# Four-direction gated selective state-space scan with local branch and projection

A Trainium2 kernel in raw Bass, and a series of changes to it. Each change is traced through the code, then its result is given.

Each of 8 batches prepares decay tables, walks 32 tiles of 512 pixels (4 directions of 8 tiles) and ends with projection, normalisation and a store. In `run_tiles` the body for t projects blocks for tiles t + 1 and t + 2, runs the four 128-pixel chunks of tile t, and emits the output of tile t - 1. TensorE writes the eight banks of `ps`, ScalarE and VectorE evacuate them, GpSimd finishes sums, and SyncE reloads the weights `wx`, `wz` and `wo`. Counting semaphores order the bodies, with `p_wait` deriving from `P_USES` the previous reader of a shared bank; barriers that count `S["phase"]` in fives separate the phases.

## The inputs

The reference program's inputs, by name, type and shape:

~~~text
x: float32 [8, 128, 64, 64]
L0_conv_pos_proj_w: float32 [128, 128]
L0_conv_local_w: float32 [128, 1, 3, 3]
L0_conv_W_in: float32 [4, 128, 648]
L0_conv_conv_w: float32 [4, 4, 384]
L0_conv_A_log: float32 [4, 8]
L0_conv_dt_bias: float32 [4, 8]
L0_conv_Dp: float32 [4, 8]
L0_conv_norm_w: float32 [4, 256]
L0_conv_W_out: float32 [4, 256, 128]
L0_conv_se_w1: float32 [5, 2]
L0_conv_se_b1: float32 [2]
L0_conv_se_w2: float32 [2, 5]
L0_conv_se_b2: float32 [5]
L0_conv_proj_w: float32 [128, 640]
L0_conv_gn_gamma: float32 [128]
L0_conv_gn_beta: float32 [128]
~~~

## The kernel

This version passes the check below. Parts that the changes do not touch are left out, as marked.

~~~python
from contextlib import ExitStack
import numpy as np
import concourse.bass as bass
from concourse import mybir
F32 = mybir.dt.float32
BF16 = mybir.dt.bfloat16
ALU = mybir.AluOpType
ACT = mybir.ActivationFunctionType
AX_X = mybir.AxisListType.X
BATCH, CH, HEIGHT, WIDTH = 8, 128, 64, 64
PIX = HEIGHT * WIDTH
DIRS = 4
STATE = 64
HEADS, HEAD = 8, 32
INNER = HEADS * HEAD
CONV = INNER + 2 * STATE
XBLK = CONV // 128
TAPS = 4
CHUNK = 128
TILE = 512
CPT = TILE // CHUNK
TPD = PIX // TILE
TILES = DIRS * TPD
NCHUNK = PIX // CHUNK
BRANCHES = 5
GROUP = CH // 8
REP = 4
SPLIT = 3
EPS = 1e-5
C_IDENT, C_TRI, C_LAST, C_GROUP, C_POS = 0, 128, 256, 384, 512
C_SEL, C_NEG, C_FLAG, C_GE1, C_GE2, C_GE0 = 576, 608, 640, 680, 681, 682
C_COLS = 683
V_ALOG, V_DTB, V_DP, V_W1, V_B1, V_W2, V_B2 = 0, 32, 64, 96, 106, 108, 118
V_COLS = 123
# ... lines 35 to 58 left out
def build(nc, a, out):
    ctx = ExitStack()
    with ctx:
        def sb(name, shape, dt=F32):
            return ctx.enter_context(nc.sbuf_tensor(name, shape, dt))
        def sem(name):
            return ctx.enter_context(nc.semaphore(name))
        useq = sb("useq", [128, DIRS * PIX])
        local = sb("local", [128, PIX])
        arena1 = sb("arena1", [128, PIX])
        arena2 = sb("arena2", [128, 3 * (3 + TILE) + 6 * TILE])
        csp = sb("csp", [128, PIX], BF16)
        sel = sb("sel", [128, DIRS * HEADS], BF16)
        ident_b = sb("ident_b", [128, 128], BF16)
        later = sb("later", [128, 128], BF16)
        neg = sb("neg", [128, DIRS * HEADS], BF16)
        const = sb("const", [128, C_COLS])
        vbc = sb("vbc", [128, V_COLS])
        ones = sb("ones", [128, 128])
        dt_tok = sb("dt_tok", [128, DIRS * NCHUNK * HEADS])
        wdt_tok = sb("wdt_tok", [128, DIRS * NCHUNK * HEADS])
        dec_bc = sb("dec_bc", [128, DIRS * NCHUNK * 4])
        wz = sb("wz", [128, INNER])
        sel_e = sb("sel_e", [128, DIRS * INNER], BF16)
        wo_all = sb("wo_all", [128, DIRS * 2 * CH])
        wdt = sb("wdt", [128, DIRS * 32])
        wx = sb("wx", [128, CONV])
        wo = sb("wo", [128, 2 * CH])
        taps = sb("taps", [128, DIRS * XBLK * TAPS])
        lw = sb("lw", [128, 9])
        pw_t = sb("pw_t", [128, BRANCHES * CH])
        posw_t = sb("posw_t", [128, CH])
        pos = sb("pos", [128, 2 * 64])
        gnp = sb("gnp", [128, 2])
        nw_t = sb("nw_t", [128, 8])
        d_col = sb("d_col", [128, DIRS * 2])
        dirpar = sb("dirpar", [128, 2])
        sums = sb("sums", [128, BRANCHES * TPD])
        small = sb("small", [128, 64])
        xs = sb("xs", [128, 2 * CPT * CONV])
        c_low = sb("c_low", [64, 2 * CPT * CHUNK])
        xbg = sb("xbg", [128, 2 * 448])
        xdt = sb("xdt", [128, 2 * INNER])
        xw = sb("xw", [128, 2 * INNER])
        xd = sb("xd", [128, 2 * INNER])
# ... lines 104 to 116 left out
        ps = ctx.enter_context(nc.psum_tensor("ps", [128, 8 * 512], F32))
        def bank(n, lo=0, hi=512):
            return ps[:, 512 * n + lo:512 * n + hi]
        B_PX, B_T, B_D, B_Y, B_PZ, B_S = 0, 1, 2, 4, 6, 7
# ... lines 121 to 123 left out
        RAW = 3 + TILE
# ... lines 125 to 131 left out
        S = {n: sem(n) for n in (
# ... lines 133 to 140 left out
        SETUP_BARS, BATCH_BARS = 7, 17
        def settle(eng):
            eng.sem_inc(S["settled"], 1)
        def barrier(eng, count):
            eng.drain().then_inc(S["phase"], 1)
            eng.wait_ge(S["phase"], 5 * (count + 1))
            settle(eng)
        def bar(eng, b, n):
            barrier(eng, SETUP_BARS + b * BATCH_BARS + n)
        def alive(t):
            return not isinstance(t, int) or 0 <= t < TILES
        def first(t):
            return isinstance(t, int) and t == 0
        def lagged(t, c, lag):
            return (t, c - lag) if c >= lag else (t - 1, c - lag + CPT)
        def tile_no(b, t):
            return b * TILES + t
        def chunk_no(b, t, c):
            return (b * TILES + t) * CPT + c
        def earlier(eng, name, b, t, c, lag):
            if not (first(t) and c < lag):
                eng.wait_ge(S[name], chunk_no(b, t, c) - lag + 1)
        def heads(ap, n=HEAD):
            p, h = ap.shape
            return ap.unsqueeze(2).broadcast_to([p, h, n])
        def by_head(ap):
            return ap.rearrange("p (h d) -> p h d", h=HEADS)
        def table(tab, t, c, n=HEADS):
            ap = tab[:, bass.ds((t * CPT + c) * n, n)]
            return heads(ap)
        P_USES = {B_PX: (("xbc", 1, 0), ("xbc", 2, 0), ("xbc", 0, 1), ("out", 0, -2)),
                  B_PZ: (("z", 0, -1), ("e", 1, -1), ("z", 1, -1), ("e", 0, 0))}
        READ_OUT = {"xbc": ("xbc_evac", XBLK), "out": ("o_evac", 1),
                    "z": ("gate_done", 2), "e": ("ecs_ready", 2)}
        def p_wait(pe, b, i, kind, part=0):
            uses = [u for us in P_USES.values() if (kind, part) in [x[:2] for x in us] for u in us]
            at = [u[:2] for u in uses].index((kind, part))
            for back in range(1, 4 * len(uses)):
                k, body = (at - back) % len(uses), i + (at - back) // len(uses)
                name, part_, lag = uses[k]
                if alive(body + lag):
                    evac, per = READ_OUT[name]
                    pe.wait_ge(S[evac], per * tile_no(b, body + lag) + part_ + 1)
                    return
        RING = 2 * CPT
        def slot(odd, c, lag=0):
            return (CPT * odd + c - lag) % RING
        def xs_of(s):
            return xs[:, s * CONV:s * CONV + CONV].rearrange("p (j t) -> p j t", j=XBLK)
        def c_of(s):
            return c_low[:, s * CHUNK:s * CHUNK + CHUNK]
        def pair_of(ap, c):
            return ap[:, TILE * (c // 2):TILE * (c // 2) + TILE].rearrange("p (m t) -> p m t", m=2)[
                :, :, CHUNK * (c % 2):CHUNK * (c % 2) + CHUNK]
        def two(ap):
            return ap.rearrange("p (m t) -> p m t", m=2)
        def buf(t_, c, w):
            return t_[:, (c % 2) * w:(c % 2) * w + w]
        def run_tiles(eng, b, body):
            for t in range(-2, 4):
                body(eng, b, t, t % 2)
            with eng.Fori(2, TILES // 2 - 1) as u:
                body(eng, b, u * 2, 0)
                body(eng, b, u * 2 + 1, 1)
            for t in range(TILES - 2, TILES + 2):
                body(eng, b, t, t % 2)
        def sp_setup(sp):
            L = S["loaded"]
            sp.dma_start(const[:, :], a["shape_const"]).then_inc(L, 16)
            for name, at, n in (("A_log", V_ALOG, 32), ("dt_bias", V_DTB, 32), ("Dp", V_DP, 32)):
                sp.dma_start(vrow[0:1, at:at + n], a[name].rearrange("(o d) h -> o (d h)", o=1)).then_inc(L, 16)
            for name, at, n in (("se_w1", V_W1, 10), ("se_w2", V_W2, 10)):
                sp.dma_start(vrow[0:1, at:at + n], a[name].rearrange("(o d) h -> o (d h)", o=1)).then_inc(L, 16)
            for name, at, n in (("se_b1", V_B1, 2), ("se_b2", V_B2, 5)):
                sp.dma_start(vrow[0:1, at:at + n], a[name].rearrange("(o d) -> o d", o=1)).then_inc(L, 16)
            w_in = a["W_in"].rearrange("d c n -> c d n")
            sp.dma_start(small[:, 0:32].rearrange("p (d n) -> p d n", d=DIRS),
                         w_in[:, :, INNER + CONV:INNER + CONV + HEADS]).then_inc(L, 16)
            sp.dma_start(wo_all[:, :].rearrange("p (d m o) -> p d m o", d=DIRS, m=2),
                         a["W_out"].rearrange("d (m k) o -> k d m o", m=2)).then_inc(L, 16)
            sp.dma_start(lw[:, :], a["local_w"].rearrange("c u i j -> c (u i j)")).then_inc(L, 16)
            sp.dma_start(gnp[:, 0:1], a["gn_gamma"].rearrange("(c o) -> c o", o=1)).then_inc(L, 16)
            sp.dma_start(gnp[:, 1:2], a["gn_beta"].rearrange("(c o) -> c o", o=1)).then_inc(L, 16)
            sp.dma_start(arena1[:, 0:640], a["proj_w"]).then_inc(L, 16)
            sp.dma_start(arena1[:, 640:768], a["pos_proj_w"]).then_inc(L, 16)
            sp.dma_start(arena1[0:8, 768:896], a["norm_w"].rearrange("d (m k) -> (d m) k", m=2)).then_inc(L, 16)
            sp.dma_start(arena1[0:16, 1024:1024 + CONV], a["conv_w"].rearrange("d k c -> (d k) c")).then_inc(L, 16)
            sp.wait_ge(L, 16 * 17)
            for n in range(SETUP_BARS):
                barrier(sp, n)
        def sp_body(sp, b, t, odd):
            i = t + 1
            if alive(t - 1):
                if not first(t - 1):
                    sp.wait_ge(S["out_ready"], tile_no(b, t - 1))
                    settle(sp)
                sp.dma_start(wo[:, :], wo_all[:, bass.ds((t - 1) // TPD * 2 * CH, 2 * CH)]).then_inc(S["wo_loaded"], 16)
            if alive(i + 1):
                if not first(i + 1):
                    sp.wait_ge(S["xbc_ready"], 3 * tile_no(b, i + 1))
                    settle(sp)
                load_w(sp, i + 1, wx, INNER, INNER + CONV, "wx_loaded")
            if alive(i):
                if not first(i):
                    sp.wait_ge(S["z_ready"], 2 * tile_no(b, i))
                    settle(sp)
                load_w(sp, i, wz, 0, INNER, "wz_loaded")
        def load_w(sp, i, dst, lo, hi, name):
            d = i // TPD
            w = a["W_in"][d, :, lo:hi] if isinstance(d, int) else \
                a["W_in"][bass.ds(d, 1), :, lo:hi].rearrange("d c n -> c (d n)")
            sp.dma_start(dst[:, :], w).then_inc(S[name], 16)
        def sp_program(sp):
            sp_setup(sp)
            with sp.Fori(0, BATCH) as b:
                x_img = a["x"][bass.ds(b, 1)].rearrange("b c h w -> c (b h w)")
                sp.dma_start(seq[:, 0, :], x_img).then_inc(S["x_loaded"], 16)
                sp.wait_ge(S["x_loaded"], 32 * b + 16)
                settle(sp)
                for n in range(15):
                    bar(sp, b, n)
                run_tiles(sp, b, sp_body)
                bar(sp, b, 15)
                sp.dma_start(work2, x_img).then_inc(S["x_loaded"], 16)
                sp.wait_ge(S["x_loaded"], 32 * b + 32)
                out_img = out[bass.ds(b, 1)].rearrange("b c h w -> c (b h w)")
                for q in range(4):
                    sp.wait_ge(S["part_ready"], 4 * b + q + 1)
                    sp.dma_start(out_img[:, q * 1024:(q + 1) * 1024], work2[:, q * 1024:(q + 1) * 1024])\
                        .then_inc(S["stored"], 16)
                sp.wait_ge(S["stored"], 64 * b + 64)
                settle(sp)
                bar(sp, b, 16)
# ... lines 274 to 290 left out
        def pe_prep(pe, b):
# ... lines 292 to 310 left out
            for q in range(2):
                mm.matmul(bank(q), const[:, C_LAST:C_LAST + 128], wdt_tok[:, 512 * q:512 * q + 512],
                          start=True, stop=True)
            for n in range(10, 15):
                bar(pe, b, n)
        def pe_body(pe, b, t, odd):
            mm = nc.tensor
            i = t + 1
            for c in range(CPT):
                if c == 3 and alive(t - 1):
                    pe.wait_ge(S["sq_ready"], CPT * tile_no(b, t))
                    pe.wait_ge(S["xbg_ready"], chunk_no(b, t, 3) if alive(t) else chunk_no(b, t, 0))
                    for j in range(CPT):
                        for m in range(2):
                            last = mm.matmul(bank(B_T, 448 + j, 449 + j),
                                             sq[:, TILE * m + CHUNK * j:TILE * m + CHUNK * j + CHUNK],
                                             ones[:, 0:1], start=(m == 0), stop=(m == 1))
                    last.then_inc(S["ss_ready"], 1)
                if alive(t):
                    chunk_head(pe, b, t, c, slot(odd, c))
                if c == 0 and alive(t - 2):
                    pe.wait_ge(S["r_ready"], tile_no(b, t - 2) + 1)
                    pe.wait_ge(S["s_upd"], chunk_no(b, t, 0) - 1 if alive(t - 1) else chunk_no(b, t - 1, 0))
                    for j in range(CPT):
                        last = mm.matmul(bank(B_S, CHUNK * j, CHUNK * j + CHUNK),
                                         rms[:, j:j + 1].broadcast_to([128, 128]), ident, start=True, stop=True)
                    last.then_inc(S["rbc_mm"], 1)
                tb, cb = lagged(t, c, 1)
                if alive(tb):
                    if c == 0 and alive(t - 2):
                        pe.wait_ge(S["rbc_ready"], tile_no(b, t - 2) + 1)
                    chunk_tail(pe, b, tb, cb, slot(odd, c, 1))
                if c == 0:
                    project_xbc(pe, b, i, 1)
                    project_z(pe, b, i, t, 0)
                if c == 1:
                    project_xbc(pe, b, i, 2)
                    spread_cs(pe, b, i, t, 1)
                if c == 2:
                    project_xbc(pe, b, i + 1, 0)
                    project_z(pe, b, i, t, 1)
                if c == 3:
                    if alive(t - 1):
                        pe.wait_ge(S["wo_loaded"], 16 * tile_no(b, t - 1) + 16)
                        p_wait(pe, b, i, "out")
                        for m in range(2):
                            last = mm.matmul(bank(B_PX), wo[:, 128 * m:128 * m + 128],
                                             ygs[1 - odd][:, TILE * m:TILE * m + TILE],
                                             start=(m == 0), stop=(m == 1))
                        last.then_inc(S["out_ready"], 1)
                    spread_cs(pe, b, i, i, 0)
        def project_xbc(pe, b, i, j):
            if not alive(i):
                return
            n = tile_no(b, i)
            if j == 0:
                pe.wait_ge(S["wx_loaded"], 16 * n + 16)
            p_wait(pe, b, i - 1 if j == 0 else i, "xbc", j)
            nc.tensor.matmul(bank(B_PX), wx[:, 128 * j:128 * j + 128], useq[:, bass.ds(i * TILE, TILE)],
                             start=True, stop=True).then_inc(S["xbc_ready"], 1)
        def project_z(pe, b, i, tile, pair):
            if not alive(tile):
                return
            n = tile_no(b, tile)
            if pair == 0:
                pe.wait_ge(S["wz_loaded"], 16 * n + 16)
            p_wait(pe, b, i, "z", pair)
            for m in range(2):
                last = nc.tensor.matmul(bank(B_PZ, 256 * m, 256 * m + 256), wz[:, 128 * m:128 * m + 128],
                                        useq[:, bass.ds(tile * TILE + 256 * pair, 256)], start=True, stop=True)
            last.then_inc(S["z_ready"], 1)
        def spread_cs(pe, b, i, tile, pair):
            if not alive(tile):
                return
            p_wait(pe, b, i, "e", pair)
            d = tile // TPD
            for m in range(2):
                last = nc.tensor.matmul(bank(B_PZ, 256 * m, 256 * m + 256),
                                        sel_e[:, bass.ds(d * INNER + 128 * m, 128)],
                                        csp[:, bass.ds(tile % TPD * TILE + 256 * pair, 256)],
                                        start=True, stop=True)
            last.then_inc(S["e_ready"], 1)
        def chunk_head(pe, b, t, c, at):
            mm = nc.tensor
            k = chunk_no(b, t, c)
            pe.wait_ge(S["silu_done"], k + 1)
            earlier(pe, "xbg_ready", b, t, c, 1)
            for j in range(2):
                mm.transpose(bank(B_T, 128 * j, 128 * j + 128), xs_of(at)[:, j, :], ident)
            mm.transpose(bank(B_T, 256, 320), xs_of(at)[0:64, 2, :], ident[0:64, 0:64])
            mm.matmul(bank(B_T, 320, 448), xs_of(at)[0:64, 2, :], c_of(at),
                      start=True, stop=True).then_inc(S["tbank_ready"], 1)
            earlier(pe, "l_ready", b, t, c, 1)
            d = t // TPD
            cols = csp[:, bass.ds(t % TPD * TILE + c * CHUNK, CHUNK)]
            for q in range(2):
                for h in range(4):
                    mm.matmul(bank(B_D + q, 128 * h, 128 * h + 128),
                              sel[:, bass.ds(d * HEADS + 4 * q + h, 1)].broadcast_to([128, 128]), cols,
                              start=(h == 0), stop=False, skip_group_check=True)
                mm.matmul(bank(B_D + q), ident_b[:, :], later[:, :].unsqueeze(1).broadcast_to([128, 4, 128]),
                          start=False, stop=False, skip_group_check=True)
                last = mm.matmul(bank(B_D + q), cols,
                                 neg[:, bass.ds(d * HEADS + 4 * q, 4)].unsqueeze(2).broadcast_to([128, 4, 128]),
                                 start=False, stop=True, skip_group_check=True)
            last.then_inc(S["d_ready"], 1)
        def chunk_tail(pe, b, t, c, at):
            mm = nc.tensor
            k = chunk_no(b, t, c)
            pe.wait_ge(S["x_ready"], k + 1)
            earlier(pe, "s_upd", b, t, c, 1)
            for m in range(2):
                last = mm.matmul(bank(B_S, 0, CHUNK)[64 * m:64 * m + 64],
                                 buf(xbg, c, 448)[:, 256:320], buf(xw, c, INNER)[:, 128 * m:128 * m + 128],
                                 start=True, stop=True)
            last.then_inc(S["st_ready"], 1)
            pe.wait_ge(S["m_ready"], k + 1)
            earlier(pe, "ysum_done", b, t, c, 1)
            for h in range(HEADS):
                q = h % 4
                mm.matmul(ps[32 * q:32 * q + 32, 512 * (B_Y + h // 4):512 * (B_Y + h // 4) + CHUNK],
                          buf(xdt, c, INNER)[:, HEAD * h:HEAD * h + HEAD], mix[:, c % 2, h, :],
                          start=True, stop=True)
            mm.matmul(bank(B_Y, 128, 256), buf(st, c, CHUNK)[0:64, :], c_of(at),
                      start=True, stop=True)
            mm.matmul(bank(B_Y + 1, 128, 256), buf(st, c, CHUNK)[64:128, :], xs_of(at)[64:128, 2, :],
                      start=True, stop=True).then_inc(S["b_done"], 1)
        def image_rows(d, q):
            v = seq[:, d, :].rearrange("p (a b) -> p a b", b=64)
# ... lines 440 to 450 left out
        POST = 14
        def step(eng, b, n):
            eng.wait_ge(S["post_step"], POST * b + n)
        def pe_post(pe, b):
            mm = nc.tensor
            bar(pe, b, 15)
            for q in range(TPD):
                o = bank(q % 4).rearrange("p (h w) -> p h w", w=64)
                n = TPD * b + q
                if q >= 4:
                    pe.wait_ge(S["proj_evac"], n - 3)
                for d in range(DIRS):
                    for src, rows, cols in image_rows(d, q):
                        mm.matmul(o[:, rows, cols], pw_t[:, 128 * (d + 1):128 * (d + 2)], src,
                                  start=(d == 0), stop=False, skip_group_check=True)
                mm.matmul(bank(q % 4), pw_t[:, 0:128], local[:, 512 * q:512 * q + 512], start=False, stop=True,
                          skip_group_check=True).then_inc(S["proj_ready"], 1)
            step(pe, b, 1)
            mm.matmul(bank(4, 0, BRANCHES), ones[:, :], small[:, 0:5], start=True, stop=True)\
# ... lines 470 to 477 left out
        def pe_program(pe):
            pe_setup(pe)
            with pe.Fori(0, BATCH) as b:
                pe_prep(pe, b)
                run_tiles(pe, b, pe_body)
                pe_post(pe, b)
        def act_setup(act):
            barrier(act, 0)
            barrier(act, 1)
            barrier(act, 2)
            barrier(act, 3)
            barrier(act, 4)
            act.activation(small[:, 43:44], small[:, 41:42], ACT.Exp)
            barrier(act, 5)
            barrier(act, 6)
        def act_prep(act, b):
# ... lines 494 to 500 left out
            P_ = S["prep_step"]
            act.activation(work1, ps[:, :], ACT.Abs, bias=dirpar[:, 1:2]).then_inc(P_, 1)
            act.activation(work2, ps[:, :], ACT.Relu, bias=dirpar[:, 1:2])
            act.wait_ge(P_, 3 * b + 1)
            act.activation(work1, work1, ACT.Exp, scale=-1.0).then_inc(P_, 1)
            act.wait_ge(P_, 3 * b + 2)
            act.activation(work1, work1, ACT.Ln, bias=1.0).then_inc(P_, 1)
            bar(act, b, 4)
            bar(act, b, 5)
            bar(act, b, 6)
            tok = ps[:, :].rearrange("p (j d r h) -> p j d r h", j=NCHUNK, d=DIRS, r=REP)
            for d in range(DIRS):
                act.activation(tab_view(wdt_tok)[:, d], tok[:, :, d, 0, :], ACT.Copy)
            bar(act, b, 7)
            bar(act, b, 8)
            bar(act, b, 9)
            bar(act, b, 10)
            for m in range(2):
                half = slice(64 * m, 64 * m + 64)
                act.activation(dec_bc[half, :].rearrange("p (k h) -> p k h", h=4),
                               ps[half, 0:1024].rearrange("p (k h) -> p k h", h=HEADS)[:, :, 4 * m:4 * m + 4], ACT.Exp)
            bar(act, b, 11)
            bar(act, b, 12)
            act.activation(wdt_tok[:, :], wdt_tok[:, :], ACT.Exp)
            bar(act, b, 13)
            bar(act, b, 14)
        def tab_view(tab):
            return tab[:, :].rearrange("p (d j h) -> p d j h", d=DIRS, j=NCHUNK)
        def act_body(act, b, t, odd):
            i = t + 1
            for c in range(CPT):
# ... lines 532 to 541 left out
                if alive(t):
# ... lines 543 to 545 left out
                    earlier(act, "m_ready", b, t, c, 2)
                    act.activation(buf(xbg, c, 448), bank(B_T, 0, 448), ACT.Copy).then_inc(S["xbg_ready"], 1)
                if c == 0 and alive(t - 2):
                    n = tile_no(b, t - 2)
                    act.wait_ge(S["rbc_mm"], n + 1)
                    if not first(t - 2):
                        act.wait_ge(S["o_evac"], n)
                    act.activation(rbc[:, :], bank(B_S), ACT.Copy).then_inc(S["rbc_ready"], 1)
                if alive(t):
                    act.wait_ge(S["d_ready"], k + 1)
                    act.activation(decay[:, c % 2].rearrange("p h t -> p (h t)"), ps[:, 512 * B_D:512 * B_D + 1024],
                                   ACT.Exp).then_inc(S["l_ready"], 1)
                tq, cq = lagged(t, c, 3)
                if alive(tq):
                    act.wait_ge(S["yg_ready"], chunk_no(b, tq, cq) + 1)
                    if not first(tq):
                        act.wait_ge(S["ss_ready"], tile_no(b, tq))
                    sl = slice(CHUNK * cq, CHUNK * cq + CHUNK)
                    act.activation(two(sq[:, :])[:, :, sl],
                                   two(ygs[odd if c >= 3 else 1 - odd][:, :])[:, :, sl], ACT.Square)\
                        .then_inc(S["sq_ready"], 1)
                if c < XBLK and alive(i):
                    n = tile_no(b, i)
                    act.wait_ge(S["conv_done"], 3 * n + c + 1)
                    if not first(i):
                        act.wait_ge(S["silu_done"], CPT * n)
                    act.activation(tanh[:, c, :], conv[:, c, :], ACT.Tanh).then_inc(S["tanh_done"], 1)
                if c == 0:
                    evac_xbc(act, b, i, 1)
                    first_tap(act, b, i, 1)
                    tanh_z(act, b, t, 0)
                if c == 1:
                    evac_xbc(act, b, i, 2)
                    first_tap(act, b, i, 2)
                    exp_cs(act, b, t, 1)
                if c == 2:
                    evac_xbc(act, b, i + 1, 0)
                    tanh_z(act, b, t, 1)
                if c == 3:
                    exp_cs(act, b, i, 0)
        def evac_xbc(act, b, i, j):
            if not alive(i):
                return
            n = tile_no(b, i)
            act.wait_ge(S["xbc_ready"], 3 * n + j + 1)
            if not first(i):
                act.wait_ge(S["conv_done"], 3 * n + j - 2)
            act.activation(raw[:, j, 3:3 + TILE], bank(B_PX), ACT.Copy).then_inc(S["xbc_evac"], 1)
        def first_tap(act, b, i, j):
            if not alive(i):
                return
            n = XBLK * tile_no(b, i) + j
            if not first(i):
                act.wait_ge(S["silu_done"], CPT * tile_no(b, i))
            act.wait_ge(S["xbc_evac"], n + 1)
            act.activation(conv[:, j, :], raw[:, j, 0:TILE], ACT.Copy,
                           scale=taps[:, bass.ds(i // TPD * XBLK * TAPS + j * TAPS, 1)]).then_inc(S["first_tap"], 1)
        def tanh_z(act, b, tile, pair):
            if not alive(tile):
                return
            n = tile_no(b, tile)
            act.wait_ge(S["z_ready"], 2 * n + pair + 1)
            if not (first(tile) and pair == 0):
                act.wait_ge(S["gate_done"], 2 * n + pair)
            act.activation(thz[:, :], bank(B_PZ), ACT.Tanh, scale=0.5).then_inc(S["thz_ready"], 1)
        def exp_cs(act, b, tile, pair):
            if not alive(tile):
                return
            n = tile_no(b, tile)
            act.wait_ge(S["e_ready"], 2 * n + pair + 1)
            if not first(tile):
                act.wait_ge(S["y1_done"], CPT * n - CPT + 2 * pair + 2)
            act.activation(ecs[:, TILE * pair:TILE * pair + TILE], bank(B_PZ), ACT.Exp).then_inc(S["ecs_ready"], 1)
        def act_post(act, b):
            bar(act, b, 15)
            for q in range(TPD):
                act.wait_ge(S["proj_ready"], TPD * b + q + 1)
                act.activation(work1[:, 512 * q:512 * q + 512], bank(q % 4), ACT.Copy).then_inc(S["proj_evac"], 1)
            step(act, b, 4)
            act.activation(small[:, 8:10], small[:, 8:10], ACT.Gelu_apprx_tanh).then_inc(S["post_step"], 1)
            step(act, b, 6)
            act.activation(small[:, 12:17], small[:, 12:17], ACT.Tanh, scale=0.5).then_inc(S["post_step"], 1)
            step(act, b, 14)
            for q in range(4):
                act.activation(work1[:, 1024 * q:1024 * q + 1024], work1[:, 1024 * q:1024 * q + 1024],
                               ACT.Gelu_apprx_tanh, scale=small[:, 28:29], bias=small[:, 29:30])\
                    .then_inc(S["stat_step"], 1)
            bar(act, b, 16)
        def act_program(act):
            act_setup(act)
            with act.Fori(0, BATCH) as b:
                act_prep(act, b)
                run_tiles(act, b, act_body)
                act_post(act, b)
        def dve_setup(dve):
# ... lines 641 to 682 left out
        def dve_prep(dve, b):
# ... lines 684 to 686 left out
            LS = S["local_step"]
            n_local = 11
            v.tensor_tensor(img, img, pos[:, 0:64].unsqueeze(2).broadcast_to([128, 64, 64]), ALU.add).then_inc(LS, 1)
            dve.wait_ge(LS, n_local * b + 1)
            v.tensor_tensor(img, img, pos[:, 64:128].unsqueeze(1).broadcast_to([128, 64, 64]), ALU.add)\
                .then_inc(LS, 1)
            bar(dve, b, 1)
            acc = local[:, :].rearrange("p (h w) -> p h w", w=64)
            v.tensor_scalar(acc, img, lw[:, 4:5], None, ALU.mult).then_inc(LS, 1)
            n = 3
            for dh in (-1, 0, 1):
                for dw in (-1, 0, 1):
                    if dh == 0 and dw == 0:
                        continue
                    h0, h1 = max(0, -dh), 64 - max(0, dh)
                    w0, w1 = max(0, -dw), 64 - max(0, dw)
                    tap = 3 * (dh + 1) + dw + 1
                    dve.wait_ge(LS, n_local * b + n)
                    v.scalar_tensor_tensor(acc[:, h0:h1, w0:w1], img[:, h0 + dh:h1 + dh, w0 + dw:w1 + dw],
                                           lw[:, tap:tap + 1], acc[:, h0:h1, w0:w1], ALU.mult, ALU.add)\
                        .then_inc(LS, 1)
                    n += 1
            bar(dve, b, 2)
            v.memset(sums[:, 1:TPD], 0.0)
            bar(dve, b, 3)
            bar(dve, b, 4)
            SC = S["scan_step"]
            n_scan = 7
            v.tensor_tensor(work1, work1, work2, ALU.add).then_inc(SC, 1)
            dve.wait_ge(SC, n_scan * b + 1)
            v.tensor_scalar(work2, work1, dirpar[:, 0:1], None, ALU.mult).then_inc(SC, 1)
            dve.wait_ge(SC, n_scan * b + 2)
            for j in range(NCHUNK):
                w = work2[:, 128 * j:128 * j + 128]
                v.tensor_tensor_scan(w, ones[:, :], w, 0.0, ALU.mult, ALU.add)
            bar(dve, b, 5)
            v.tensor_copy(csp[:, :], work2).then_inc(SC, 1)
            bar(dve, b, 6)
            v.scalar_tensor_tensor(work2, csp[:, :], const[:, C_GE1:C_GE1 + 1], work2, ALU.mult, ALU.add)\
                .then_inc(SC, 1)
            dve.wait_ge(SC, n_scan * b + 4)
# ... lines 728 to 743 left out
            bar(dve, b, 13)
            v.tensor_tensor(wdt_tok[:, :], wdt_tok[:, :], dt_tok[:, :], ALU.mult).then_inc(S["wdt_step"], 1)
            dve.wait_ge(S["wdt_step"], b + 1)
            v.memset(tab_view(wdt_tok)[:, :, NCHUNK - 1, :], 0.0)
            v.memset(dec_bc[:, :].rearrange("p (d j h) -> p d j h", d=DIRS, h=4)[:, :, NCHUNK - 1, :], 0.0)
            v.memset(raw[:, :, 0:3], 0.0)
            bar(dve, b, 14)
        def dve_body(dve, b, t, odd):
            i = t + 1
            for c in range(CPT):
# ... lines 754 to 780 left out
        def carry_state(dve, b, t, c):
            if not alive(t):
                return
            k = chunk_no(b, t, c)
            dve.wait_ge(S["st_ready"], k + 1)
            dve.wait_ge(S["sdec_ready"], k + 1)
            earlier(dve, "b_done", b, t, c, 1)
            nc.vector.tensor_tensor(buf(st, c + 1, CHUNK), bank(B_S, 0, CHUNK), st_dec[:, :], ALU.add)\
                .then_inc(S["s_upd"], 1)
        def mix_chunk(dve, b, t, c):
            if not alive(t):
                return
            dve.wait_ge(S["l_ready"], chunk_no(b, t, c) + 1)
            earlier(dve, "b_done", b, t, c, 2)
            nc.vector.tensor_tensor(mix[:, c % 2], decay[:, c % 2],
                                    buf(xbg, c, 448)[:, 320:448].unsqueeze(1).broadcast_to([128, HEADS, CHUNK]),
                                    ALU.mult).then_inc(S["m_ready"], 1)
        def y_carried(dve, b, t, c):
            if not alive(t):
                return
            dve.wait_ge(S["ecs_ready"], 2 * tile_no(b, t) + c // 2 + 1)
            dve.wait_ge(S["b_done"], chunk_no(b, t, c) + 1)
            earlier(dve, "ysum_done", b, t, c, 1)
            nc.vector.tensor_tensor(two(y1[:, :]), y_banks[:, :, 128:256], pair_of(ecs, c), ALU.mult)\
                .then_inc(S["y1_done"], 1)
        def y_sum(dve, b, t, c):
            if not alive(t):
                return
            earlier(dve, "yg_ready", b, t, c, 2)
            dve.wait_ge(S["y1_done"], chunk_no(b, t, c) + 1)
            nc.vector.tensor_tensor(two(buf(y2, c, INNER)), y_banks[:, :, 0:128], two(y1[:, :]), ALU.add)\
                .then_inc(S["ysum_done"], 1)
        def scale_out(dve, b, tile):
            if not alive(tile):
                return
            n = tile_no(b, tile)
            dve.wait_ge(S["out_ready"], n + 1)
            dve.wait_ge(S["rbc_ready"], n + 1)
            nc.vector.scalar_tensor_tensor(useq[:, bass.ds(tile * TILE, TILE)], bank(B_PX), 1.0, rbc[:, :],
                                           ALU.mult, ALU.mult, accum_out=sums[:, bass.ds(TPD + tile, 1)])\
                .then_inc(S["o_evac"], 1)
        def tap(dve, b, i, j, k):
            if not alive(i) or (k == 0 and j > 0):
                return
# ... lines 825 to 827 left out
            if k == 0:
                dve.wait_ge(S["xbc_evac"], n + 1)
                if not first(i):
                    dve.wait_ge(S["conv_done"], n - 2)
                    dve.wait_ge(S["silu_done"], CPT * tile_no(b, i))
                v.tensor_scalar(conv[:, j, :], raw[:, j, 0:TILE], w, None, ALU.mult).then_inc(S["tap_done"], 1)
                return
            if k == 1 and j > 0:
                dve.wait_ge(S["first_tap"], 2 * tile_no(b, i) + j)
            else:
                taps_before = (0, TAPS - 1, 2 * TAPS - 2)[j]
                dve.wait_ge(S["tap_done"], (3 * TAPS - 2) * tile_no(b, i) + taps_before + k)
            v.scalar_tensor_tensor(conv[:, j, :], raw[:, j, k:k + TILE], w, conv[:, j, :],
                                   ALU.mult, ALU.add).then_inc(S["tap_done"], 1)
        def keep_tail(dve, b, i, j):
            if not alive(i):
                return
            nc.vector.tensor_scalar(raw[:, j, 0:3], raw[:, j, TILE:TILE + 3],
                                    const[:, bass.ds(C_FLAG + i + 1, 1)], None, ALU.mult)\
                .then_inc(S["conv_done"], 1)
        def gate_z(dve, b, tile, pair):
            if not alive(tile):
                return
            n = tile_no(b, tile)
            dve.wait_ge(S["thz_ready"], 2 * n + pair + 1)
            if not first(tile):
                dve.wait_ge(S["yg_ready"], CPT * n - CPT + 2 * pair + 2)
            nc.vector.scalar_tensor_tensor(gate[:, TILE * pair:TILE * pair + TILE], thz[:, :], 1.0, bank(B_PZ),
                                           ALU.add, ALU.mult).then_inc(S["gate_done"], 1)
        def silu(dve, b, i, c, odd):
            if not alive(i):
                return
# ... lines 860 to 868 left out
            v.scalar_tensor_tensor(c_of(slot(odd, c, -CPT)), tanh[64:128, 2, cols], 1.0, conv[64:128, 2, cols],
                                   ALU.add, ALU.mult).then_inc(S["silu_done"], 1)
        def order_parts(d):
            im = lambda x: x.rearrange("p (h w) -> p h w", w=64)
# ... lines 873 to 882 left out
        def dve_post(dve, b):
            v = nc.vector
            bar(dve, b, 15)
            P_ = S["post_step"]
# ... lines 887 to 893 left out
            SS = S["fuse_step"]
            n_fuse = 8
            v.reduce_sum(small[:, 6:8], small[:, 44:54].rearrange("p (j i) -> p j i", j=2), AX_X).then_inc(SS, 1)
            dve.wait_ge(SS, n_fuse * b + 1)
            v.tensor_tensor(small[:, 8:10], small[:, 6:8], vbc[:, V_B1:V_B1 + 2], ALU.add).then_inc(P_, 1)
            step(dve, b, 5)
            w2 = vbc[:, V_W2:V_W2 + 10].rearrange("p (j i) -> p i j", j=2)
# ... lines 901 to 904 left out
            dve.wait_ge(SS, n_fuse * b + 3)
            v.tensor_tensor(small[:, 12:17], small[:, 54:59], vbc[:, V_B2:V_B2 + 5], ALU.add).then_inc(P_, 1)
            step(dve, b, 7)
            v.tensor_scalar(small[:, 12:17], small[:, 12:17], 0.5, 0.5, ALU.mult, ALU.add).then_inc(P_, 1)
            stats = gate[:, 0:6 * TPD]
            for q in range(TPD):
                dve.wait_ge(S["proj_evac"], TPD * b + q + 1)
                last = v.bn_stats(stats[:, 6 * q:6 * q + 6], work1[:, 512 * q:512 * q + 512])
            last.then_inc(SS, 1)
# ... lines 914 to 922 left out
            v.scalar_tensor_tensor(small[:, 24:25], small[:, 23:24], small[:, 23:24], small[:, 21:22],
                                   ALU.mult, ALU.add).then_inc(P_, 1)
            step(dve, b, 13)
            v.tensor_scalar(small[:, 25:26], bank(6, 0, 1), EPS, None, ALU.add).then_inc(SS, 1)
            dve.wait_ge(S["var_done"], (TILES + 1) * b + TILES + 1)
            v.tensor_tensor(small[:, 28:29], small[:, 26:27], gnp[:, 0:1], ALU.mult).then_inc(SS, 1)
# ... lines 929 to 933 left out
            FS = S["tap_done_post"]
            n = 0
            v.scalar_tensor_tensor(work2, local[:, :], small[:, 12:13], work2, ALU.mult, ALU.add).then_inc(FS, 1)
            for d in range(DIRS):
                n += 1
# ... lines 939 to 944 left out
            for q in range(4):
                dve.wait_ge(S["stat_step"], 4 * b + q + 1)
                w = slice(1024 * q, 1024 * q + 1024)
                v.tensor_tensor(work2[:, w], work2[:, w], work1[:, w], ALU.add).then_inc(S["part_ready"], 1)
            bar(dve, b, 16)
        S["tap_done_post"] = sem("branch_added")
        def dve_program(dve):
            dve_setup(dve)
            with dve.Fori(0, BATCH) as b:
                dve_prep(dve, b)
                run_tiles(dve, b, dve_body)
                dve_post(dve, b)
        def pool_setup(pool):
            for n in range(SETUP_BARS):
                barrier(pool, n)
        def pool_prep(pool, b):
            g = nc.gpsimd
            bar(pool, b, 0)
            bar(pool, b, 1)
            img = seq[:, 0, :].rearrange("p (h w) -> p h w", w=64)
            for d in (2, 3):
                for pick, dst in order_parts(d):
                    g.tensor_copy(dst, pick(seq[:, 0, :]))
            for n in range(2, 15):
                bar(pool, b, n)
        def pool_body(pool, b, t, odd):
            g = nc.gpsimd
            for c in range(CPT):
                ty, cy = lagged(t, c, 2)
                if alive(ty):
# ... lines 975 to 977 left out
                    y_, xd_ = buf(y2, cy, INNER), buf(xd, cy, INNER)
                    g.tensor_tensor(y_, y_, xd_, ALU.add).then_inc(S["y3_done"], 1)
                    pool.wait_ge(S["gate_done"], 2 * tile_no(b, ty) + cy // 2 + 1)
                    if not first(ty):
# ... lines 982 to 987 left out
                if c == 3 and alive(t - 1):
                    n = tile_no(b, t - 1)
                    pool.wait_ge(S["ss_evac"], n + 1)
                    settle(pool)
                    g.tensor_scalar(var[:, :], var[:, :], 4 * EPS, None, ALU.add).then_inc(S["var_done"], 1)
                    if not first(t - 1):
                        pool.wait_ge(S["rbc_mm"], n)
# ... lines 995 to 1014 left out
        def pool_post(pool, b):
            bar(pool, b, 15)
            pool.wait_ge(S["fuse_step"], 8 * b + 6)
            nc.gpsimd.tensor_tensor(small[:, 26:27], small[:, 25:26], small[:, 60:61], ALU.pow)\
                .then_inc(S["var_done"], 1)
            bar(pool, b, 16)
        def pool_program(pool):
            pool_setup(pool)
            with pool.Fori(0, BATCH) as b:
                pool_prep(pool, b)
                run_tiles(pool, b, pool_body)
                pool_post(pool, b)
        block = ctx.enter_context(nc.Block())
        @block.sync
        def _(sp):
            sp_program(sp)
        @block.tensor
        def _(pe):
            pe_program(pe)
        @block.scalar
        def _(act):
            act_program(act)
        @block.vector
        def _(dve):
            dve_program(dve)
        @block.gpsimd
        def _(pool):
            pool_program(pool)
_INS = ["x", "L0_conv_pos_proj_w", "L0_conv_local_w", "L0_conv_W_in", "L0_conv_conv_w", "L0_conv_A_log",
        "L0_conv_dt_bias", "L0_conv_Dp", "L0_conv_norm_w", "L0_conv_W_out", "L0_conv_se_w1", "L0_conv_se_b1",
        "L0_conv_se_w2", "L0_conv_se_b2", "L0_conv_proj_w", "L0_conv_gn_gamma", "L0_conv_gn_beta"]
def kernel(**inputs):
# ... lines 1047 to 1050 left out
    for name in _INS:
        arr = np.ascontiguousarray(inputs[name])
        arrays[f"in_{name}_dram"] = arr
        aps[name.replace("L0_conv_", "")] = nc.dram_tensor(
            f"in_{name}_dram", arr.shape, mybir.dt.from_np(arr.dtype), kind="ExternalInput").ap()
    arrays["shape_const_dram"] = shape_constants()
    aps["shape_const"] = nc.dram_tensor("shape_const_dram", (128, C_COLS), F32, kind="ExternalInput").ap()
    out = nc.dram_tensor("out_0_dram", (BATCH, CH, HEIGHT, WIDTH), F32, kind="ExternalOutput").ap()
# ... lines 1059 to 1062 left out
~~~

## The check

Each version is built for the chip and then run in the instruction-level simulator with its race detector on. The run must end, and the outputs must be finite and agree with the reference within bounds. A version can fail by a data race (a PSUM bank conflict among them), a semaphore race, a deadlock, NaN or inf, wrong values, a read of memory that it has not written, or a refusal by the build. The simulator fills memory that was never written with NaN and refuses most reads of bytes that still belong to an earlier tile.

## Change 1, to the kernel above

~~~diff
--- before.py
+++ after.py
@@ -82,7 +82,7 @@
         sel_e = sb("sel_e", [128, DIRS * INNER], BF16)
         wo_all = sb("wo_all", [128, DIRS * 2 * CH])
         wdt = sb("wdt", [128, DIRS * 32])
-        wx = sb("wx", [128, CONV])
+        wx = sb("wx", [128, 2 * CONV])
         wo = sb("wo", [128, 2 * CH])
         taps = sb("taps", [128, DIRS * XBLK * TAPS])
         lw = sb("lw", [128, 9])
@@ -168,7 +168,7 @@
         def table(tab, t, c, n=HEADS):
             ap = tab[:, bass.ds((t * CPT + c) * n, n)]
             return heads(ap)
-        P_USES = {B_PX: (("xbc", 1, 0), ("xbc", 2, 0), ("xbc", 0, 1), ("out", 0, -2)),
+        P_USES = {B_PX: (("xbc", 2, 0), ("xbc", 0, 1), ("xbc", 1, 1), ("out", 0, -2)),
                   B_PZ: (("z", 0, -1), ("e", 1, -1), ("z", 1, -1), ("e", 0, 0))}
         READ_OUT = {"xbc": ("xbc_evac", XBLK), "out": ("o_evac", 1),
                     "z": ("gate_done", 2), "e": ("ecs_ready", 2)}
@@ -236,20 +236,23 @@
                     settle(sp)
                 sp.dma_start(wo[:, :], wo_all[:, bass.ds((t - 1) // TPD * 2 * CH, 2 * CH)]).then_inc(S["wo_loaded"], 16)
             if alive(i + 1):
+                if not (isinstance(i, int) and i <= 0):
+                    sp.wait_ge(S["xbc_ready"], XBLK * tile_no(b, i))
+                    settle(sp)
                 if not first(i + 1):
-                    sp.wait_ge(S["xbc_ready"], 3 * tile_no(b, i + 1))
+                    sp.wait_ge(S["wx_loaded"], 16 * tile_no(b, i + 1))
                     settle(sp)
-                load_w(sp, i + 1, wx, INNER, INNER + CONV, "wx_loaded")
+                load_w(sp, i + 1, wx[:, (1 - odd) * CONV:(2 - odd) * CONV], INNER, INNER + CONV, "wx_loaded")
             if alive(i):
                 if not first(i):
                     sp.wait_ge(S["z_ready"], 2 * tile_no(b, i))
                     settle(sp)
-                load_w(sp, i, wz, 0, INNER, "wz_loaded")
+                load_w(sp, i, wz[:, :], 0, INNER, "wz_loaded")
         def load_w(sp, i, dst, lo, hi, name):
             d = i // TPD
             w = a["W_in"][d, :, lo:hi] if isinstance(d, int) else \
                 a["W_in"][bass.ds(d, 1), :, lo:hi].rearrange("d c n -> c (d n)")
-            sp.dma_start(dst[:, :], w).then_inc(S[name], 16)
+            sp.dma_start(dst, w).then_inc(S[name], 16)
         def sp_program(sp):
             sp_setup(sp)
             with sp.Fori(0, BATCH) as b:
@@ -326,8 +329,6 @@
                                              sq[:, TILE * m + CHUNK * j:TILE * m + CHUNK * j + CHUNK],
                                              ones[:, 0:1], start=(m == 0), stop=(m == 1))
                     last.then_inc(S["ss_ready"], 1)
-                if alive(t):
-                    chunk_head(pe, b, t, c, slot(odd, c))
                 if c == 0 and alive(t - 2):
                     pe.wait_ge(S["r_ready"], tile_no(b, t - 2) + 1)
                     pe.wait_ge(S["s_upd"], chunk_no(b, t, 0) - 1 if alive(t - 1) else chunk_no(b, t - 1, 0))
@@ -335,19 +336,21 @@
                         last = mm.matmul(bank(B_S, CHUNK * j, CHUNK * j + CHUNK),
                                          rms[:, j:j + 1].broadcast_to([128, 128]), ident, start=True, stop=True)
                     last.then_inc(S["rbc_mm"], 1)
+                if alive(t):
+                    chunk_head(pe, b, t, c, slot(odd, c))
                 tb, cb = lagged(t, c, 1)
                 if alive(tb):
                     if c == 0 and alive(t - 2):
                         pe.wait_ge(S["rbc_ready"], tile_no(b, t - 2) + 1)
                     chunk_tail(pe, b, tb, cb, slot(odd, c, 1))
                 if c == 0:
-                    project_xbc(pe, b, i, 1)
+                    project_xbc(pe, b, i, i, 2, odd)
                     project_z(pe, b, i, t, 0)
                 if c == 1:
-                    project_xbc(pe, b, i, 2)
+                    project_xbc(pe, b, i, i + 1, 0, 1 - odd)
                     spread_cs(pe, b, i, t, 1)
                 if c == 2:
-                    project_xbc(pe, b, i + 1, 0)
+                    project_xbc(pe, b, i, i + 1, 1, 1 - odd)
                     project_z(pe, b, i, t, 1)
                 if c == 3:
                     if alive(t - 1):
@@ -359,15 +362,16 @@
                                              start=(m == 0), stop=(m == 1))
                         last.then_inc(S["out_ready"], 1)
                     spread_cs(pe, b, i, i, 0)
-        def project_xbc(pe, b, i, j):
-            if not alive(i):
-                return
-            n = tile_no(b, i)
+        def project_xbc(pe, b, i, tile, j, half):
+            if not alive(tile):
+                return
+            n = tile_no(b, tile)
             if j == 0:
                 pe.wait_ge(S["wx_loaded"], 16 * n + 16)
-            p_wait(pe, b, i - 1 if j == 0 else i, "xbc", j)
-            nc.tensor.matmul(bank(B_PX), wx[:, 128 * j:128 * j + 128], useq[:, bass.ds(i * TILE, TILE)],
-                             start=True, stop=True).then_inc(S["xbc_ready"], 1)
+            p_wait(pe, b, i, "xbc", j)
+            nc.tensor.matmul(bank(B_PX), wx[:, half * CONV + 128 * j:half * CONV + 128 * j + 128],
+                             useq[:, bass.ds(tile * TILE, TILE)], start=True, stop=True)\
+                .then_inc(S["xbc_ready"], 1)
         def project_z(pe, b, i, tile, pair):
             if not alive(tile):
                 return
@@ -555,6 +559,8 @@
                     act.wait_ge(S["d_ready"], k + 1)
                     act.activation(decay[:, c % 2].rearrange("p h t -> p (h t)"), ps[:, 512 * B_D:512 * B_D + 1024],
                                    ACT.Exp).then_inc(S["l_ready"], 1)
+                if c < 2:
+                    first_tap(act, b, i, c + 1)
                 tq, cq = lagged(t, c, 3)
                 if alive(tq):
                     act.wait_ge(S["yg_ready"], chunk_no(b, tq, cq) + 1)
@@ -571,15 +577,13 @@
                         act.wait_ge(S["silu_done"], CPT * n)
                     act.activation(tanh[:, c, :], conv[:, c, :], ACT.Tanh).then_inc(S["tanh_done"], 1)
                 if c == 0:
-                    evac_xbc(act, b, i, 1)
-                    first_tap(act, b, i, 1)
+                    evac_xbc(act, b, i, 2)
                     tanh_z(act, b, t, 0)
                 if c == 1:
-                    evac_xbc(act, b, i, 2)
-                    first_tap(act, b, i, 2)
+                    evac_xbc(act, b, i + 1, 0)
                     exp_cs(act, b, t, 1)
                 if c == 2:
-                    evac_xbc(act, b, i + 1, 0)
+                    evac_xbc(act, b, i + 1, 1)
                     tanh_z(act, b, t, 1)
                 if c == 3:
                     exp_cs(act, b, i, 0)
~~~

The change doubles wx into two halves that alternate by tile, moves each block projection and its evacuation one projection slot earlier, and reorders chunk_head and first_tap. Two things are to be checked: whether the new P_USES order for B_PX makes p_wait name the true previous reader at every project_xbc and output matmul, and whether the wx half that load_w fills has had its last project_xbc read.

In pe_body, bank B_PX is written at c == 0 by block 2 of tile i, at c == 1 and c == 2 by blocks 0 and 1 of tile i + 1, and at c == 3 by the output of tile t - 1, which is i - 2. The tuple lists `("xbc", 2, 0), ("xbc", 0, 1), ("xbc", 1, 1), ("out", 0, -2)`: the same order and lags. One step back, block 2 awaits o_evac of tile i - 3, and the output awaits the xbc_evac count of block 1 of tile i + 1. act_body evacuates the blocks in that sequence and scale_out raises o_evac once per tile, so each count names the last reader.

Tile T is loaded in body T - 2 into half `1 - odd`. Blocks 0 and 1 read `1 - odd` there; block 2 reads `odd` in body T - 1, where the parity has flipped, so the half is the same. Its former tile, i - 1, brings xbc_ready to `XBLK * tile_no(b, i)`, which SP awaits. Tiles 0 and 1 take different halves after barriers. The wx_loaded wait keeps one wx load in flight. The moved chunk_head writes banks 1 to 3, the rms matmuls bank 7, and evac_xbc and first_tap keep their own waits on conv_done and silu_done.

Verdict: it passes the check.

Result: the version passed the check.

## Change 2, to the kernel above

~~~diff
--- before.py
+++ after.py
@@ -82,7 +82,7 @@
         sel_e = sb("sel_e", [128, DIRS * INNER], BF16)
         wo_all = sb("wo_all", [128, DIRS * 2 * CH])
         wdt = sb("wdt", [128, DIRS * 32])
-        wx = sb("wx", [128, CONV])
+        wx = sb("wx", [128, 2 * CONV])
         wo = sb("wo", [128, 2 * CH])
         taps = sb("taps", [128, DIRS * XBLK * TAPS])
         lw = sb("lw", [128, 9])
@@ -236,20 +236,23 @@
                     settle(sp)
                 sp.dma_start(wo[:, :], wo_all[:, bass.ds((t - 1) // TPD * 2 * CH, 2 * CH)]).then_inc(S["wo_loaded"], 16)
             if alive(i + 1):
+                if not (isinstance(i, int) and i <= 0):
+                    sp.wait_ge(S["xbc_ready"], XBLK * tile_no(b, i))
+                    settle(sp)
                 if not first(i + 1):
-                    sp.wait_ge(S["xbc_ready"], 3 * tile_no(b, i + 1))
+                    sp.wait_ge(S["wx_loaded"], 16 * tile_no(b, i + 1))
                     settle(sp)
-                load_w(sp, i + 1, wx, INNER, INNER + CONV, "wx_loaded")
+                load_w(sp, i + 1, wx[:, (1 - odd) * CONV:(2 - odd) * CONV], INNER, INNER + CONV, "wx_loaded")
             if alive(i):
                 if not first(i):
                     sp.wait_ge(S["z_ready"], 2 * tile_no(b, i))
                     settle(sp)
-                load_w(sp, i, wz, 0, INNER, "wz_loaded")
+                load_w(sp, i, wz[:, :], 0, INNER, "wz_loaded")
         def load_w(sp, i, dst, lo, hi, name):
             d = i // TPD
             w = a["W_in"][d, :, lo:hi] if isinstance(d, int) else \
                 a["W_in"][bass.ds(d, 1), :, lo:hi].rearrange("d c n -> c (d n)")
-            sp.dma_start(dst[:, :], w).then_inc(S[name], 16)
+            sp.dma_start(dst, w).then_inc(S[name], 16)
         def sp_program(sp):
             sp_setup(sp)
             with sp.Fori(0, BATCH) as b:
@@ -326,8 +329,6 @@
                                              sq[:, TILE * m + CHUNK * j:TILE * m + CHUNK * j + CHUNK],
                                              ones[:, 0:1], start=(m == 0), stop=(m == 1))
                     last.then_inc(S["ss_ready"], 1)
-                if alive(t):
-                    chunk_head(pe, b, t, c, slot(odd, c))
                 if c == 0 and alive(t - 2):
                     pe.wait_ge(S["r_ready"], tile_no(b, t - 2) + 1)
                     pe.wait_ge(S["s_upd"], chunk_no(b, t, 0) - 1 if alive(t - 1) else chunk_no(b, t - 1, 0))
@@ -555,6 +556,8 @@
                     act.wait_ge(S["d_ready"], k + 1)
                     act.activation(decay[:, c % 2].rearrange("p h t -> p (h t)"), ps[:, 512 * B_D:512 * B_D + 1024],
                                    ACT.Exp).then_inc(S["l_ready"], 1)
+                if c < 2:
+                    first_tap(act, b, i, c + 1)
                 tq, cq = lagged(t, c, 3)
                 if alive(tq):
                     act.wait_ge(S["yg_ready"], chunk_no(b, tq, cq) + 1)
@@ -571,15 +574,13 @@
                         act.wait_ge(S["silu_done"], CPT * n)
                     act.activation(tanh[:, c, :], conv[:, c, :], ACT.Tanh).then_inc(S["tanh_done"], 1)
                 if c == 0:
-                    evac_xbc(act, b, i, 1)
-                    first_tap(act, b, i, 1)
+                    evac_xbc(act, b, i, 2)
                     tanh_z(act, b, t, 0)
                 if c == 1:
-                    evac_xbc(act, b, i, 2)
-                    first_tap(act, b, i, 2)
+                    evac_xbc(act, b, i + 1, 0)
                     exp_cs(act, b, t, 1)
                 if c == 2:
-                    evac_xbc(act, b, i + 1, 0)
+                    evac_xbc(act, b, i + 1, 1)
                     tanh_z(act, b, t, 1)
                 if c == 3:
                     exp_cs(act, b, i, 0)
~~~

The change doubles wx and alternates its loads between halves, removes the chunk_head call from its place in pe_body, and moves first_tap and the evac_xbc calls earlier on the scalar engine. Two things are to be checked: whether project_xbc reads the half of wx that load_w filled for its tile, and whether tbank_ready and d_ready still receive every increment that act_body waits for.

project_xbc still reads `wx[:, 128 * j:128 * j + 128]`, so its blocks always use columns 0 to 383. load_w now fills `wx[:, (1 - odd) * CONV:(2 - odd) * CONV]` with CONV = 384. In body t = -2, odd is 0 and tile 0 lands in columns 384 to 767. In body t = -1, odd is 1 and tile 1 lands in columns 0 to 383. PE issues block 0 of tile 0 in body -2 at c == 2, after wx_loaded reaches 16, and reads columns 0 to 127, where its weights are not.

For tile 1, SP has i = 0, so the xbc_ready wait is skipped and only wx_loaded >= 16 remains. That same count releases the matmul. One increment frees both the read and the overwrite of columns 0 to 127, and nothing orders them: a data race on wx.

At the second place, pe_body loses chunk_head and with it `last.then_inc(S["d_ready"], 1)`, which act_body awaits under `if alive(t):`. That starvation begins at t = 0, after the race in body -1.

Verdict: it fails with a data race.

Result: the version failed with a data race.

~~~text
RaceCondition: Single-core race (core 0)
WRITE(wx) without proper synchronization with prior op READ(wx) which is PE instruction #112, but this WRITE is only synchronized with PE instructions through #111. The current op is SDMA packets on HWDGE queue of SP (qSPDynamicHW) engines 0,1,2,3,4,5,6,7,8,9,10,11,12,13,14,15 (#19 on engine 0).
Prior Instruction I-728 :  PE Matmult wait:S[wx_loaded]>=R[PE_tmp_725] out=[dt.float32@ps_set:[[4096, 128], [1, 512]]] in=[dt.float32@useq_set:[[16384, 128], [1, 512]], dt.float32@wx_set:[[768, 128], [1, 128]]] start_tensor_calc=True stop_tensor_calc=True tile_size=(128, 128) tile_position=(0, 0)  update:S[xbc_ready]++1
[cut]
~~~

## Change 3, on top of change 1

~~~diff
--- before.py
+++ after.py
@@ -239,9 +239,6 @@
                 if not (isinstance(i, int) and i <= 0):
                     sp.wait_ge(S["xbc_ready"], XBLK * tile_no(b, i))
                     settle(sp)
-                if not first(i + 1):
-                    sp.wait_ge(S["wx_loaded"], 16 * tile_no(b, i + 1))
-                    settle(sp)
                 load_w(sp, i + 1, wx[:, (1 - odd) * CONV:(2 - odd) * CONV], INNER, INNER + CONV, "wx_loaded")
             if alive(i):
                 if not first(i):
~~~

The change removes the wait on wx_loaded that sp_body made before issuing the next load_w into wx, and leaves the wait on xbc_ready. Two things are to be checked: whether the half of wx being refilled has had its last read by project_xbc, and whether each wx_loaded count that project_xbc waits for can be reached only once that tile's own load has fully landed.

Tile i + 1 goes into the half that tile i - 1 used. The third block of tile i - 1 raises xbc_ready to `XBLK * tile_no(b, i)`, and SP still waits for that count. For i = -1 and i = 0 the wait is skipped, but tile 0 fills columns 384 to 767 and tile 1 columns 0 to 383, and the barriers before run_tiles separate both from an earlier batch. The half is free when it is refilled.

In body t = -2, SP issues the load for tile 0. alive(i) is false for i = -1, so no wz load follows. In body t = -1, alive(t - 1) is false and i = 0 skips the xbc_ready wait, so the load for tile 1 goes out with no wait between the two. Each adds 16 to wx_loaded.

PE waits for `16 * n + 16`, which is 16 for tile 0 of the first batch. The Trainium skill's DMA page says a DMA's engines count separately, and that two DMAs in flight on one semaphore let a later one's early increments fill an earlier one's count. The 16 can therefore include increments of tile 1, and block 0 can read columns not yet landed: a semaphore race on wx_loaded.

Verdict: it fails with a semaphore race.

Result: the version failed with a semaphore race.

~~~text
SemaphoreRace: PE (I-696) waits for semaphore $113 wx_loaded >= 16, which can be met by SP (I-214) (incremented it to 16) and also by SP (I-215) (incremented it to 32): on hardware the wait may pass after either.
~~~
